# A change to a kernel

A Trainium2 kernel in Tile for eight cores. Each change is traced through the code before it is run; then its result is given, and at the end why.

## The inputs

From the reference program:

~~~python
kernel_name = 'mk_prb_d1_jaxref_r8_a6505d'
~~~

The reference program's inputs, by name, type and shape, before any split over the cores:

~~~text
L0_attn_x: bfloat16 [2, 2048, 128]
L0_attn_Wq: bfloat16 [128, 128]
L0_attn_Wk: bfloat16 [128, 128]
L0_attn_Wv: bfloat16 [128, 128]
L0_attn_Wo: bfloat16 [128, 128]
L0_attn_Wf: bfloat16 [16, 128]
L0_attn_delta: bfloat16 [16]
L0_attn_norm_weight: bfloat16 [128]
L0_ffn_Wr: bfloat16 [8, 128]
L0_ffn_W1: bfloat16 [8, 512, 128]
L0_ffn_W2: bfloat16 [8, 128, 512]
L0_ffn_W3: bfloat16 [8, 512, 128]
~~~

## The kernel

This version passes the check below.

~~~python
import numpy as np
import ml_dtypes
from concourse import mybir, bass
AF = mybir.ActivationFunctionType
ALU = mybir.AluOpType
AX = mybir.AxisListType
F32, BF, F16 = mybir.dt.float32, mybir.dt.bfloat16, mybir.dt.float16
ACT = mybir.EngineType.Activation
ALLC = [list(range(8))]
def input_shard_spec():
    e8 = ("core_a", "core_b", "hbm")
    return {
        "L0_attn_x": ("core_a", ("core_b", "hbm"), None),
        "L0_ffn_W1": (e8, None, None),
        "L0_ffn_W2": (e8, None, None),
        "L0_ffn_W3": (e8, None, None),
    }
def _tables():
    p = np.arange(128)
    c = np.arange(128)
    i = np.arange(32)
    same = (p[:, None] // 32) == (c[None] // 32)
    b = {}
    b["SU"] = same & (p[:, None] > c[None])
    b["TRI"] = same & (p[:, None] <= c[None])
    b["triS"] = (p[:, None] < c[None])
    b["BD"] = (p[:, None] // 8 == c[None] // 8)
    b["BM"] = ((p % 32 // 8)[:, None] == (i // 8)[None])
    b["NEG"] = np.where(i[None] < (p % 32)[:, None], -30000.0, 0.0)
    b["code"] = np.tile(8.0 - np.arange(1, 8), 4)[None].repeat(128, 0)
    b["M16"] = np.repeat((p % 32)[:, None] <= i[None], 16, axis=1)
    off, o, tabs = {}, 0, []
    for t in (b,):
        o = 0
        for k, v in t.items():
            off[k] = (len(tabs), o, o + v.shape[1])
            o += v.shape[1]
        tabs.append(np.concatenate([np.asarray(v, np.float32) for v in t.values()], 1).astype(ml_dtypes.bfloat16))
    g = np.zeros((8, 128, 8), np.float32)
    for r in range(8):
        for q in range(8):
            g[r, :, q] = float(q // 4 == r // 4 and q < r)
    return tabs, off, g
class _Sched:
    LAT = {"PE": 240, "DVE": 140, "ACT": 160, "POOL": 140, "SP": 100, "DMA": 0}
    def __init__(self, banks):
        self.ops, self.wr, self.banks = [], {}, banks
    def op(self, eng, fn, r=(), w=(), ps=(), t0=0, lat=None, pri=0, after=()):
        eng = eng if isinstance(eng, dict) else dict([eng])
        i = len(self.ops)
        deps = set(after)
        for k in r:
            deps |= set(self.wr[k])
        for k in w:
            self.wr.setdefault(k, []).append(i)
        self.ops.append(dict(i=i, eng=eng, fn=fn, deps=deps, ps=tuple(ps), t0=t0, lat=lat, pri=pri))
        return i
    def run(self):
        ops = self.ops
        succ = [[] for _ in ops]
        for o in ops:
            for d in o["deps"]:
                succ[d].append(o["i"])
        rank = [0] * len(ops)
        for o in reversed(ops):
            d = min(o["eng"].values())
            rank[o["i"]] = o["pri"] + d + max([rank[k] + 100 for k in succ[o["i"]]], default=0)
        users = {}
        for o in ops:
            for p in o["ps"]:
                users.setdefault(p, set()).add(o["i"])
        free = {}
        bank = [0.0] * self.banks
        held = {}
        start, end, eng_of = {}, {}, {}
        left = {o["i"]: len(o["deps"]) for o in ops}
        todo = {o["i"] for o in ops if not o["deps"]}
        order = []
        while todo:
            best = None
            for i in todo:
                o = ops[i]
                need = [p for p in o["ps"] if p not in held]
                avail = sorted(bank)
                if len(need) > len(avail):
                    continue
                tb = avail[len(need) - 1] if need else 0
                for e, d in o["eng"].items():
                    t = max(free.get(e, 0), o["t0"], tb)
                    for k in o["deps"]:
                        l = ops[k]["lat"]
                        if l is None:
                            l = self.LAT[eng_of[k]]
                        if e == "PE" and eng_of[k] == "PE":
                            l = 0
                        t = max(t, end[k] + l)
                    key = (t, -rank[i], t + d, i)
                    if best is None or key < best[0]:
                        best = (key, i, e, t, d, need)
            assert best is not None, "no bank"
            _, i, e, t, d, need = best
            todo.discard(i)
            o = ops[i]
            start[i], end[i], eng_of[i] = t, t + d, e
            free[e] = t + d
            for p in need:
                bank.sort()
                bank.pop(0)
                held[p] = True
            for p in o["ps"]:
                users[p].discard(i)
                held[p] = max(held[p] if held[p] is not True else 0, t + d + 100)
                if not users[p]:
                    bank.append(held[p])
            order.append((t, i))
            for k in succ[i]:
                left[k] -= 1
                if not left[k]:
                    todo.add(k)
        assert len(order) == len(ops)
        for _, i in sorted(order):
            ops[i]["fn"](eng_of[i])
        return max(end.values()), start, end, eng_of
def kernel(tc, ins, outs):
    nc = tc.nc
    out = outs[0]
    x = ins["L0_attn_x"]
    tabs, off, gt = _tables()
    tbd = nc.inline_tensor(tabs[0], name="ctab_b")
    gtd = nc.inline_tensor(gt, name="ctab_g")
    def act_set(k):
        return nc.scalar.add_instruction(mybir.InstLoadActFuncSet(
            name=nc.get_next_instruction_name(), act_func_set_id=k, engine=ACT, ins=[], outs=[]))
    with (
        tc.sbuf_pool(name="wrk", bufs=1) as wp,
        tc.psum_pool(name="mm", bufs=8) as pm,
        tc.manual_schedule(),
    ):
        sc_ = _Sched(8)
        op = sc_.op
        ENG = {"DVE": nc.vector, "ACT": nc.scalar, "POOL": nc.gpsimd, "PE": nc.tensor, "SP": nc.sync}
        pst = {}
        def ps(name, shape=(128, 512), dt=F32):
            if name not in pst:
                pst[name] = pm.tile(list(shape), dt, name="mmt", tag="mm")
            return pst[name]
        def sb(name, shape, dt=BF):
            return wp.tile(list(shape), dt, name=name)
        def V(n, k=1.0):
            return ("DVE", 62 + n * 1.042 * k)
        def cp(e, o, i):
            (nc.scalar.copy if e == "ACT" else ENG[e].tensor_copy)(o, i)
        def evac(n):
            return {"ACT": 52 + n * 0.833, "DVE": 65 + n * 1.042}
        def mmc(n, cnt=1):
            return ("PE", cnt * max(n / 2.2 + 3, 27))
        xm = sb("xm", [128, 4, 128])
        w1n, w3n = sb("w1n", [128, 4, 128]), sb("w3n", [128, 4, 128])
        w2n = sb("w2n", [128, 512])
        wa = sb("wa", [128, 4, 128])
        wr, wf = sb("wr", [8, 128]), sb("wf", [16, 128])
        ctb = sb("ctb", [128, tabs[0].shape[1]])
        drow, nw = sb("drow", [1, 16]), sb("nw", [128, 1])
        gate = sb("gate", [128, 8], F32)
        def load(name, dst, src, t):
            op(("SP", 20), lambda e: nc.sync.dma_start(out=dst, in_=src), w=[name], t0=0, lat=t, pri=10 ** 6)
        load("xm", xm[:], x[0].rearrange("(p c) d -> p c d", c=4), 2650)
        load("w1n", w1n[:], ins["L0_ffn_W1"][0].rearrange("(p f) d -> p f d", f=4), 3000)
        load("w3n", w3n[:], ins["L0_ffn_W3"][0].rearrange("(p f) d -> p f d", f=4), 3400)
        load("w2n", w2n[:], ins["L0_ffn_W2"][0], 3750)
        load("wa2", wa[:, 2], ins["L0_attn_Wv"][:, :], 4000)
        load("wa1", wa[:, 1], ins["L0_attn_Wk"][:, :], 4350)
        load("ctb", ctb[:], tbd[:, :], 5300)
        load("wa0", wa[:, 0], ins["L0_attn_Wq"][:, :], 5500)
        load("wa3", wa[:, 3], ins["L0_attn_Wo"][:, :], 5900)
        def ldgate(e):
            pid = nc.sync.partition_id()
            nc.sync.dma_start(out=gate[:], in_=gtd[bass.ds(pid, 1)].rearrange("o p r -> (o p) r"))
        op(("SP", 20), ldgate, w=["gate"], lat=6500, pri=10 ** 6)
        def C(k):
            t, a, b = off[k]
            return ctb[:, a:b]
        op(("ACT", 1283), lambda e: act_set(6), w=["set6"], pri=10 ** 6)
        ident = sb("ident", [128, 128])
        ones = sb("ones", [128, 128])
        zrow = sb("zrow", [128, 512])
        op(("DVE", 150), lambda e: nc.vector.memset(ones[:], 1.0), w=["ones"], pri=10 ** 6)
        op(("DVE", 200), lambda e: nc.vector.memset(zrow[:], 0.0), w=["zrow"], pri=10 ** 6)
        op(("POOL", 250), lambda e: nc.gpsimd.affine_select(ident[:], ones[:], pattern=[[1, 128]], base=0, channel_multiplier=-1, compare_op=ALU.is_equal, fill=0.0), r=["ones"], w=["ident"], pri=10 ** 6)
        for n, d, s_ in (("wr", wr[:], ins["L0_ffn_Wr"][:, :]), ("wf", wf[:], ins["L0_attn_Wf"][:, :]),
                         ("drow", drow[:], ins["L0_attn_delta"][:].rearrange("(o h) -> o h", o=1)),
                         ("nw", nw[:], ins["L0_attn_norm_weight"][:].rearrange("(p o) -> p o", o=1))):
            op(("POOL", 500), lambda e, d=d, s_=s_: nc.gpsimd.dma_start(out=d, in_=s_), w=[n], lat=1700, pri=10 ** 5)
        def ms(name, t, v, d, eng="DVE", pri=5000):
            op((eng, d), lambda e: ENG[e].memset(t, v), w=[name], pri=pri)
        ohp = sb("ohp", [128, 49])
        ms("ohp0", ohp[:], 0.0, 60)
        ab = sb("ab", [128, 32, 16], F32)
        ms("ab0", ab[:, :, 0:1], 0.0, 45)
        z16 = sb("z16", [128, 16], F32)
        ms("z16", z16[:], 0.0, 30)
        apb = sb("apb", [128, 16])
        ms("apb0", apb[:, 0:1], 1.0, 20)
        ab8 = sb("ab8", [128, 32, 8], F32)
        ms("ab80", ab8[:, :, 0:1], 0.0, 45)
        vs = sb("vs", [128, 4, 4, 128])
        ms("vs0", vs[:], 0.0, 600)
        vb = sb("vb", [128, 16, 4, 4, 8])
        ms("vb0", vb[:], 0.0, 600)
        wkx = sb("wkx", [128, 4, 4, 4, 8])
        ms("wkx0", wkx[:], 0.0, 200)
        Wb = sb("Wb", [128, 128, 16])
        ms("Wb0", Wb[:], 0.0, 1735, "POOL", 0)
        iot = sb("iot", [128, 896], F16)
        op(("POOL", 820), lambda e: nc.gpsimd.iota(iot[:], pattern=[[1, 896]], base=0, channel_multiplier=0, allow_small_or_imprecise_dtypes=True), w=["iot"])
        negp = sb("negp", [128, 1], F16)
        op(("POOL", 100), lambda e: nc.gpsimd.iota(negp[:], pattern=[[0, 1]], base=0, channel_multiplier=-1, allow_small_or_imprecise_dtypes=True), w=["negp"])
        id16 = sb("id16", [128, 128], F16)
        op(("POOL", 230), lambda e: nc.gpsimd.tensor_copy(id16[:], ident[:]), r=["ident"], w=["id16"])
        for k in range(5):
            op(("PE", 430), lambda e, k=k: nc.tensor.matmul(ps("warm")[:], lhsT=zrow[:, 0:128], rhs=zrow[:], start=True, stop=True), r=["zrow"], w=[f"warm{k}"], ps=["warm"], pri=10 ** 6 - k)
        xT = sb("xT", [128, 4, 128])
        op(("PE", 430), lambda e: [nc.tensor.transpose(ps("xT", (128, 4, 128), BF)[:, c], xm[:, c], ident[:]) for c in range(4)], r=["xm", "ident"], w=["xTp"], ps=["xT"])
        op(evac(512), lambda e: cp(e, xT[:], ps("xT")[:]), r=["xTp"], w=["xT"], ps=["xT"])
        st6 = sb("st6", [128, 4, 6], F32)
        mv = sb("mv", [128, 4, 2], F32)
        for c in range(4):
            op(("DVE", 202), lambda e, c=c: nc.vector.bn_stats(st6[:, c], xm[:, c]), r=["xm"], w=[f"st{c}"])
        for c in range(4):
            op(("DVE", 75), lambda e, c=c: nc.vector.bn_aggr(mv[:, c], st6[:, c]), r=[f"st{c}"], w=["mv"])
        rstd = sb("rstd", [128, 4], F32)
        rs1 = sb("rs1", [128, 4], F32)
        rs2 = sb("rs2", [128, 4], F32)
        op(("DVE", 70), lambda e: nc.vector.tensor_scalar(rs1[:], mv[:, :, 1], 1e-5, None, op0=ALU.add), r=["mv"], w=["rs1"])
        op(("ACT", 97), lambda e: nc.scalar.activation(rs2[:], rs1[:], AF.Ln), r=["rs1", "set6"], w=["rs2"])
        op(("ACT", 97), lambda e: nc.scalar.activation(rstd[:], rs2[:], AF.Exp, scale=-0.5), r=["rs2"], w=["rstd"])
        wm1, wm2 = sb("wm1", [8, 1], F32), sb("wm2", [8, 1], F32)
        wrc, whi, wlo = sb("wrc", [8, 128], F32), sb("whi", [8, 128]), sb("wlo", [8, 128])
        op(V(128), lambda e: nc.vector.tensor_reduce(wm1[:], wr[:], axis=AX.X, op=ALU.add), r=["wr"], w=["wm1"])
        op(V(1), lambda e: nc.vector.tensor_scalar(wm2[:], wm1[:], 1.0 / 128.0, None, op0=ALU.mult), r=["wm1"], w=["wm2"])
        op(V(128), lambda e: nc.vector.tensor_scalar(wrc[:], wr[:], wm2[:], None, op0=ALU.subtract), r=["wm2"], w=["wrc"])
        op(V(64), lambda e: nc.vector.tensor_copy(whi[:], wrc[:]), r=["wrc"], w=["whi"])
        op(V(128), lambda e: nc.vector.tensor_tensor(wlo[:], wrc[:], whi[:], op=ALU.subtract), r=["wrc", "whi"], w=["wlo"])
        wsT = sb("wsT", [128, 32])
        wfT = wsT[:, 0:16]
        def t_ws(e):
            t = ps("ws", (128, 32), BF)
            nc.tensor.transpose(t[:, 0:16], wf[:], ident[0:16, 0:16])
            nc.tensor.transpose(t[:, 16:24], whi[:], ident[0:8, 0:8])
            nc.tensor.transpose(t[:, 24:32], wlo[:], ident[0:8, 0:8])
        op(("PE", 200), t_ws, r=["wf", "whi", "wlo", "ident"], w=["wsp"], ps=["ws"])
        op(evac(32), lambda e: cp(e, wsT[:], ps("ws")[:]), r=["wsp"], w=["wsT"], ps=["ws"])
        wown = sb("wown", [128, 4, 384])
        wall = sb("wall", [128, 4, 8, 384])
        def t_w(f):
            def go(e):
                t = ps(f"tw{f}", (128, 3, 128), BF)
                nc.tensor.transpose(t[:, 0], w1n[:, f], ident[:])
                nc.tensor.transpose(t[:, 1], w3n[:, f], ident[:])
                nc.tensor.transpose(t[:, 2], w2n[:].rearrange("d (p f) -> d f p", f=4)[:, f], ident[:])
            return go
        for f in range(4):
            op(("PE", 320), t_w(f), r=["w1n", "w3n", "w2n", "ident"], w=[f"tw{f}"], ps=[f"tw{f}"], pri=8000 if f == 0 else 0)
            op({"ACT": 371, "DVE": 330}, lambda e, f=f: cp(e, wown[:, f].rearrange("p (k c) -> p k c", k=3), ps(f"tw{f}")[:]), r=[f"tw{f}"], w=[f"wown{f}"], ps=[f"tw{f}"], pri=8000 if f == 0 else 0)
        colw = tc.collective(replica_groups=ALLC, shared_outs=[wall[:]], sems=4)
        st = {}
        def bcw(f):
            def go(e):
                if f == 0:
                    st["cw"] = colw.__enter__()
                cc = st["cw"]
                inc = cc.remote_dma_broadcast_einops(wall[:, f], wown[:, f], remote_sem=cc.sems[f], repeat="R p c -> S p R c")
                cc.wait_inc(cc.sems[f], inc, acquire=[wall[:, f]])
                if f == 3:
                    colw.__exit__(None, None, None)
            return go
        for f in range(4):
            op(("POOL", 80), bcw(f), r=[f"wown{f}"] + ([f"bc{f-1}"] if f else []), w=[f"bc{f}"], lat=0, pri=10 ** 5 - f)
            op(("DMA", 2250), lambda e: None, r=[f"bc{f}"], w=[f"wall{f}"], lat=1300 if f == 0 else 500, t0=0)
        xn = sb("xn", [128, 4, 128])
        xnT = sb("xnT", [128, 512])
        for c in range(4):
            op(V(128, 1.2), lambda e, c=c: nc.vector.tensor_scalar(xn[:, c], xm[:, c], mv[:, c, 0:1], rstd[:, c:c + 1], op0=ALU.subtract, op1=ALU.mult), r=["mv", "rstd", "xm"], w=[f"xn{c}"])
            op(("PE", 107), lambda e, c=c: nc.tensor.transpose(ps(f"xnT{c//2}", (128, 2, 128), BF)[:, c % 2], xn[:, c], ident[:]), r=[f"xn{c}"], w=[f"xnTp{c//2}"], ps=[f"xnT{c//2}"])
        for k in range(2):
            op(evac(256), lambda e, k=k: cp(e, xnT[:].rearrange("d (p c) -> d c p", c=4)[:, 2 * k:2 * k + 2], ps(f"xnT{k}")[:]), r=[f"xnTp{k}"], w=["xnT"], ps=[f"xnT{k}"])
        xns = ["xn0", "xn1", "xn2", "xn3"]
        waT = sb("waT", [128, 3, 128])
        nwf = sb("nwf", [128, 1], F32)
        woT = sb("woT", [128, 128])
        wvf = sb("wvf", [128, 4, 36])
        for k in range(4):
            op(("PE", 107), lambda e, k=k: nc.tensor.transpose(ps(f"wa{k}", (128, 128), BF)[:], wa[:, k], ident[:]), r=[f"wa{k}", "ident"], w=[f"waTp{k}"], ps=[f"wa{k}"])
        op(evac(128), lambda e: cp(e, wvf[:, :, 0:32].rearrange("d h (r v) -> d h r v", r=4), ps("wa2")[:].rearrange("d (r h v) -> d h r v", r=4, h=4)), r=["waTp2"], w=["wvf"], ps=["wa2"])
        op(evac(16), lambda e: cp(e, wvf[:, :, 32:36], wfT.rearrange("d (r h) -> d h r", r=4)), r=["wsT"], w=["wvf"])
        for k in (1, 2, 0):
            op(evac(128), lambda e, k=k: cp(e, waT[:, k], ps(f"wa{k}")[:]), r=[f"waTp{k}"], w=[f"waT{k}"], ps=[f"wa{k}"])
        op(V(1), lambda e: nc.vector.tensor_copy(nwf[:], nw[:]), r=["nw"], w=["nwf"])
        op(V(128), lambda e: nc.vector.tensor_scalar(woT[:], ps("wa3")[:], nwf[:], None, op0=ALU.mult), r=["waTp3", "nwf"], w=["woT"], ps=["wa3"])
        for h in range(4):
            op(("POOL", 150), lambda e, h=h: nc.gpsimd.tensor_copy(wkx[:, h, :, h], waT[:, 1].rearrange("d (r h v) -> d h r v", r=4, h=4)[:, h]), r=["waT1", "wkx0"], w=["wkx"])
        dl = sb("dl", [128, 20], F32)
        def t_dl(e):
            t = ps("dl", (128, 20))
            nc.tensor.matmul(t[:, 0:16], lhsT=ones[0:1, :], rhs=drow[:], start=True, stop=True, skip_group_check=True)
            for h in range(4):
                nc.tensor.matmul(t[32 * h:32 * h + 32, 16:20], lhsT=ones[0:1, 0:32], rhs=drow[:].rearrange("o (r h) -> o h r", h=4)[:, h],
                                 start=True, stop=True, skip_group_check=True)
        op(("PE", 300), t_dl, r=["ones", "drow"], w=["dlp"], ps=["dl"])
        op(V(20), lambda e: nc.vector.tensor_copy(dl[:], ps("dl")[:]), r=["dlp"], w=["dl"], ps=["dl"])
        op(("PE", 120), lambda e: [nc.tensor.matmul(ps("zn", (128, 4, 16))[:, c], lhsT=xnT[:, 128 * c:128 * c + 128], rhs=wfT, start=True, stop=True) for c in range(4)],
           r=["xnT", "wsT"], w=["znp"], ps=["zn"])
        for k in range(2):
            op(("PE", 32 * 30 + 100), lambda e, k=k: [nc.tensor.matmul(ps(f"vz{k}", (128, 8, 36))[32 * h:32 * h + 32, s], lhsT=xnT[:, 256 * k + 32 * s:256 * k + 32 * s + 32], rhs=wvf[:, h], start=True, stop=True, skip_group_check=True)
                                                for s in range(8) for h in range(4)], r=["xnT", "wvf"], w=[f"vzp{k}"], ps=[f"vz{k}"])
        z = sb("z", [128, 128], F32)
        op(V(64), lambda e: nc.vector.tensor_tensor(z[:, 64:128].rearrange("p (c h) -> p c h", c=4), ps("zn")[:], dl[:, 0:16].unsqueeze(1).to_broadcast([128, 4, 16]), op=ALU.add), r=["znp", "dl"], w=["z"], ps=["zn"])
        for k in range(2):
            op(V(32), lambda e, k=k: nc.vector.tensor_tensor(z[:, 32 * k:32 * k + 32].rearrange("p (s r) -> p s r", r=4), ps(f"vz{k}")[:, :, 32:36], dl[:, 16:20].unsqueeze(1).to_broadcast([128, 8, 4]), op=ALU.add), r=[f"vzp{k}", "dl"], w=["z"], ps=[f"vz{k}"])
        la, lb, lc = sb("la", [128, 128], F32), sb("lb", [128, 128], F32), sb("lc", [128, 128], F32)
        op(("ACT", 200), lambda e: nc.scalar.activation(la[:], z[:], AF.Abs), r=["z"], w=["la"])
        op(("ACT", 200), lambda e: nc.scalar.activation(lb[:], la[:], AF.Exp, scale=-1.0), r=["la"], w=["lb"])
        op(("ACT", 200), lambda e: nc.scalar.activation(lc[:], lb[:], AF.Ln, bias=1.0), r=["lb"], w=["lc"])
        lf = sb("lf", [128, 128])
        op(V(128), lambda e: nc.vector.scalar_tensor_tensor(lf[:], z[:], 0.0, lc[:], op0=ALU.min, op1=ALU.subtract), r=["lc", "z"], w=["lf"])
        vc = sb("vc", [128, 16, 4, 8])
        for k in range(2):
            op(evac(256), lambda e, k=k: cp(e, vc[:, 8 * k:8 * k + 8], ps(f"vz{k}")[:, :, 0:32].rearrange("p s (r v) -> p s r v", r=4)), r=[f"vzp{k}"], w=["vc"], ps=[f"vz{k}"])
        for h in range(4):
            op(("POOL", 550), lambda e, h=h: nc.gpsimd.tensor_copy(vb[32 * h:32 * h + 32, :, :, h], vc[32 * h:32 * h + 32]), r=["vc", "vb0"], w=["vb"])
        lf8 = sb("lf8", [128, 4, 128])
        op(("POOL", 550), lambda e: nc.gpsimd.tensor_copy(lf8[:].rearrange("p c (h d) -> p (c h) d", d=8), lf[:, 64:128].unsqueeze(2).to_broadcast([128, 64, 8])), r=["lf"], w=["lf8"])
        op(mmc(64), lambda e: nc.tensor.matmul(ps("ex", (128, 64))[:], lhsT=C("SU"), rhs=lf[:, 64:128], start=True, stop=True), r=["lf", "ctb"], w=["exp"], ps=["ex"])
        ex = sb("ex", [128, 64])
        op(("ACT", 105), lambda e: nc.scalar.activation(ex[:], ps("ex")[:], AF.Exp), r=["exp"], w=["ex"], ps=["ex"])
        LF = sb("LF", [128, 32, 64])
        op(("DVE", 1135), lambda e: nc.vector.tensor_tensor(
            LF[:].rearrange("p i (a b) -> p i a b", a=4),
            lf[:, 0:64].rearrange("p (a b) -> p a b", a=4).unsqueeze(1).to_broadcast([128, 32, 4, 16]),
            C("M16").rearrange("p (i b) -> p i b", i=32).unsqueeze(2).to_broadcast([128, 32, 4, 16]), op=ALU.mult), r=["lf", "ctb"], w=["LF"])
        LFv = LF[:].rearrange("p i (s r) -> p r s i", r=4)
        eL = sb("eL", [128, 512])
        a16 = sb("a16", [128, 16], F32)
        op(mmc(128, 4), lambda e: [nc.tensor.matmul(ps("eL")[:, 128 * c:128 * c + 128], lhsT=lf8[:, c], rhs=C("TRI"), start=True, stop=True) for c in range(4)], r=["lf8", "ctb"], w=["eLp"], ps=["eL"])
        op(("ACT", 65), lambda e: nc.scalar.activation(a16[:], ps("eL")[:].rearrange("p (s i) -> p s i", i=32)[:, :, 31], AF.Exp), r=["eLp"], w=["a16"], ps=["eL"])
        op(("ACT", 478), lambda e: nc.scalar.activation(eL[:], ps("eL")[:], AF.Exp), r=["eLp"], w=["eL"], ps=["eL"])
        op(("POOL", 523), lambda e: nc.gpsimd.tensor_copy(ab[:, :, 1:16], a16[:, 1:16].unsqueeze(1).to_broadcast([128, 32, 15])), r=["a16", "ab0"], w=["ab"])
        E = [sb(f"E{r}", [128, 512]) for r in range(4)]
        def mmE(r):
            def go(e):
                t = ps(f"E{r}", (128, 16, 32))
                nc.tensor.matmul(t[:], lhsT=ident[:], rhs=C("NEG").unsqueeze(1).to_broadcast([128, 16, 32]), start=True, stop=False)
                nc.tensor.matmul(t[:], lhsT=C("SU"), rhs=LFv[:, r], start=False, stop=True)
            return go
        for r in range(4):
            op(mmc(512, 2), mmE(r), r=["LF", "ctb", "ident"], w=[f"Ep{r}"], ps=[f"E{r}"])
            op(("ACT", 478), lambda e, r=r: nc.scalar.activation(E[r][:], ps(f"E{r}")[:].rearrange("p s i -> p (s i)"), AF.Exp), r=[f"Ep{r}"], w=[f"E{r}"], ps=[f"E{r}"])
        op(("ACT", 1283), lambda e: act_set(18), r=["E0", "E1", "E2", "E3", "eL", "a16", "ex", "rstd", "lc"], w=["set18"], lat=0)
        op(mmc(128, 4), lambda e: [nc.tensor.matmul(ps("kp", (128, 4, 128))[:, c], lhsT=xnT[:, 128 * c:128 * c + 128], rhs=waT[:, 1], start=True, stop=True) for c in range(4)], r=["xnT", "waT1"], w=["kp"], ps=["kp"])
        kn, kd, vn = sb("kn", [128, 4, 128]), sb("kd", [128, 4, 128]), sb("vn", [128, 4, 128])
        op(("ACT", 478), lambda e: nc.scalar.activation(kn[:], ps("kp")[:], AF.Silu), r=["kp", "set18"], w=["kn"], ps=["kp"])
        op(("DVE", 602), lambda e: nc.vector.tensor_tensor(kd[:].rearrange("p c (h d) -> p (c h) d", d=8), kn[:].rearrange("p c (h d) -> p (c h) d", d=8),
                                                           ex[:].unsqueeze(2).to_broadcast([128, 64, 8]), op=ALU.mult), r=["kn", "ex"], w=["kd"])
        op(mmc(128, 4), lambda e: [nc.tensor.matmul(ps("vp", (128, 4, 128))[:, c], lhsT=xnT[:, 128 * c:128 * c + 128], rhs=waT[:, 2], start=True, stop=True) for c in range(4)], r=["xnT", "waT2"], w=["vp"], ps=["vp"])
        op(evac(512), lambda e: cp(e, vn[:], ps("vp")[:]), r=["vp"], w=["vn"], ps=["vp"])
        for u in range(4):
            op(("POOL", 550) if u >= 2 else ("DVE", 202), lambda e, u=u: ENG[e].tensor_copy(vs[32 * u:32 * u + 32, u], vn[32 * u:32 * u + 32]), r=["vn", "vs0"], w=["vs"])
        qT = sb("qT", [128, 512])
        op(mmc(512), lambda e: nc.tensor.matmul(ps("qp")[:], lhsT=waT[:, 0], rhs=xnT[:], start=True, stop=True), r=["xnT", "waT0"], w=["qp"], ps=["qp"])
        op(("ACT", 478), lambda e: nc.scalar.activation(qT[:], ps("qp")[:], AF.Silu), r=["qp", "set18"], w=["qT"], ps=["qp"])
        kx = sb("kx", [128, 16, 4, 32])
        for h in range(4):
            op(mmc(512), lambda e, h=h: nc.tensor.matmul(ps(f"kx{h}")[:], lhsT=wkx[:, h].rearrange("d r h v -> d (r h v)"), rhs=xnT[:], start=True, stop=True), r=["wkx", "xnT", "Ep3"], w=[f"kxp{h}"], ps=[f"kx{h}"])
            op(("ACT", 478), lambda e, h=h: nc.scalar.activation(kx[:, :, h], ps(f"kx{h}")[:].rearrange("p (s i) -> p s i", i=32), AF.Silu), r=[f"kxp{h}", "set18"], w=["kx"], ps=[f"kx{h}"])
        op(mmc(128, 16), lambda e: [nc.tensor.matmul(ps("U", (128, 32, 16))[32 * r:32 * r + 32, :, 4 * c:4 * c + 4].rearrange("p v s -> p s v"),
                                                     lhsT=kd[:, c, 32 * r:32 * r + 32], rhs=vs[:, :, c, 32 * r:32 * r + 32],
                                                     start=True, stop=True, skip_group_check=True) for c in range(4) for r in range(4)], r=["kd", "vs"], w=["Up"], ps=["U"])
        Um = sb("Um", [128, 32, 16], F32)
        op(V(512), lambda e: nc.vector.tensor_tensor(Um[:], ps("U")[:], C("BM").unsqueeze(2).to_broadcast([128, 32, 16]), op=ALU.mult), r=["Up", "ctb"], w=["Um"], ps=["U"])
        S = sb("S", [128, 32, 16])
        op(("DVE", 1116), lambda e: nc.vector.tensor_tensor_scan(S[:].rearrange("p v s -> p (v s)"), ab[:].rearrange("p v s -> p (v s)"), Um[:].rearrange("p v s -> p (v s)"), 0.0, op0=ALU.mult, op1=ALU.add), r=["Um", "ab"], w=["S"])
        ap16 = sb("ap16", [128, 16], F32)
        op(V(32), lambda e: nc.vector.tensor_tensor_scan(ap16[:], a16[:], z16[:], 1.0, op0=ALU.mult, op1=ALU.add), r=["a16", "z16"], w=["ap16"])
        snd = sb("snd", [128, 33], F32)
        op(V(1), lambda e: nc.vector.tensor_copy(snd[:, 32:33], ap16[:, 15:16]), r=["ap16"], w=["snd"])
        op(V(32), lambda e: nc.vector.tensor_copy(snd[:, 0:32], S[:, :, 15]), r=["S"], w=["snd"])
        sts = sb("sts", [128, 8, 33], F32)
        def bcs(e):
            with tc.collective(replica_groups=ALLC, shared_outs=[sts[:]], sems=1) as cc:
                inc = cc.remote_dma_broadcast_einops(sts[:], snd[:], remote_sem=cc.sems[0], repeat="R p c -> S p R c")
                cc.wait_inc(cc.sems[0], inc, acquire=[sts[:]])
        op(("POOL", 80), bcs, r=["snd", "bc3"], w=["bcs"], lat=2500, pri=10 ** 5)
        for r in range(4):
            op(("POOL", 550), lambda e, r=r: nc.gpsimd.tensor_copy(Wb[32 * r:32 * r + 32, 32 * r:32 * r + 32], S[32 * r:32 * r + 32]), r=["S", "Wb0"], w=["Wb"])
        qt = sb("qt", [128, 16, 32])
        op(V(512, 0.5), lambda e: nc.vector.tensor_tensor(qt[:].rearrange("p s i -> p (s i)"), qT[:], eL[:], op=ALU.mult), r=["qT", "eL"], w=["qt"])
        op(V(16), lambda e: nc.vector.tensor_copy(apb[:, 1:16], ap16[:, 0:15]), r=["ap16", "apb0"], w=["apb"])
        qc = sb("qc", [128, 16, 32])
        op(("POOL", 1000), lambda e: nc.gpsimd.tensor_tensor(qc[:], qt[:], apb[:].unsqueeze(2).to_broadcast([128, 16, 32]), op=ALU.mult), r=["qt", "apb"], w=["qc"])
        def mmlg(e):
            t = ps("lg", (128, 4, 8))
            for c in range(4):
                nc.tensor.matmul(t[:, c], lhsT=xT[:, c], rhs=wsT[:, 16:24], start=True, stop=False)
                nc.tensor.matmul(t[:, c], lhsT=xT[:, c], rhs=wsT[:, 24:32], start=False, stop=True)
        op(mmc(8, 8), mmlg, r=["xT", "wsT"], w=["lgp"], ps=["lg"])
        lg, lm = sb("lg", [128, 4, 8], F32), sb("lm", [128, 4], F32)
        oh0, oh1 = sb("oh0", [128, 4, 7], F32), sb("oh1", [128, 4, 7], F32)
        em = sb("em", [128, 4], F32)
        oh = ohp[:, 21:49].rearrange("p (c e) -> p c e", c=4)
        code = C("code").rearrange("p (c e) -> p c e", c=4)
        def b7(t):
            return t[:].unsqueeze(2).to_broadcast([128, 4, 7])
        op(V(32), lambda e: nc.vector.tensor_tensor(lg[:], ps("lg")[:], rstd[:].unsqueeze(2).to_broadcast([128, 4, 8]), op=ALU.mult), r=["lgp", "rstd"], w=["lg"], ps=["lg"])
        op(V(28), lambda e: nc.vector.tensor_reduce(lm[:], lg[:, :, 1:8], axis=AX.X, op=ALU.max), r=["lg"], w=["lm"])
        op(V(28), lambda e: nc.vector.tensor_tensor(oh0[:], lg[:, :, 1:8], b7(lm), op=ALU.is_equal), r=["lm", "lg"], w=["oh0"])
        op(V(28), lambda e: nc.vector.tensor_tensor(oh1[:], oh0[:], code, op=ALU.mult), r=["oh0", "ctb"], w=["oh1"])
        op(V(28), lambda e: nc.vector.tensor_reduce(em[:], oh1[:], axis=AX.X, op=ALU.max), r=["oh1"], w=["em"])
        op(V(28), lambda e: nc.vector.tensor_tensor(oh, code, b7(em), op=ALU.is_equal), r=["em", "ohp0"], w=["oh"])
        def mmrk(e):
            t = ps("rk", (128, 28))
            nc.tensor.matmul(t[:], lhsT=C("triS"), rhs=ohp[:, 21:49], start=True, stop=False)
            for k in range(1, 4):
                nc.tensor.matmul(t[:], lhsT=ones[:], rhs=ohp[:, 21 - 7 * k:49 - 7 * k], start=False, stop=(k == 3))
        op(mmc(28, 4), mmrk, r=["oh", "ohp0", "ones", "ctb"], w=["rkp"], ps=["rk"])
        rk28, rk = sb("rk28", [128, 4, 7], F32), sb("rk", [128, 4], F32)
        s1, s2, bad, slot = (sb(n, [128, 4], F32) for n in ("s1", "s2", "bad", "slot"))
        slh = sb("slh", [128, 4], F16)
        op(V(28), lambda e: nc.vector.tensor_tensor(rk28[:], ps("rk")[:].rearrange("p (c e) -> p c e", c=4), oh, op=ALU.mult), r=["rkp", "oh"], w=["rk28"], ps=["rk"])
        op(V(28), lambda e: nc.vector.tensor_reduce(rk[:], rk28[:], axis=AX.X, op=ALU.add), r=["rk28"], w=["rk"])
        op(V(4), lambda e: nc.vector.tensor_scalar(s1[:], em[:], -128.0, 896.0, op0=ALU.mult, op1=ALU.add), r=["em"], w=["s1"])
        op(V(4), lambda e: nc.vector.tensor_scalar(bad[:], rk[:], 127.5, 4096.0, op0=ALU.is_gt, op1=ALU.mult), r=["rk"], w=["bad"])
        op(V(4), lambda e: nc.vector.tensor_tensor(s2[:], s1[:], rk[:], op=ALU.add), r=["rk", "s1"], w=["s2"])
        op(V(4), lambda e: nc.vector.tensor_tensor(slot[:], s2[:], bad[:], op=ALU.add), r=["s2", "bad"], w=["slot"])
        op(V(4), lambda e: nc.vector.tensor_tensor(slh[:], s2[:], bad[:], op=ALU.add), r=["s2", "bad"], w=["slh"])
        gd, gth, g0, gr = (sb(n, [128, 4], F32) for n in ("gd", "gth", "g0", "gr"))
        op(V(4), lambda e: nc.vector.tensor_tensor(gd[:], lg[:, :, 0], lm[:], op=ALU.subtract), r=["lg", "lm"], w=["gd"])
        op(("ACT", 97), lambda e: nc.scalar.activation(gth[:], gd[:], AF.Tanh, scale=0.5), r=["gd", "set18"], w=["gth"])
        op(V(4), lambda e: nc.vector.tensor_scalar(gr[:], gth[:], -0.5, 0.5, op0=ALU.mult, op1=ALU.add), r=["gth"], w=["gr"])
        op(V(4), lambda e: nc.vector.tensor_scalar(g0[:], gth[:], 0.5, 0.5, op0=ALU.mult, op1=ALU.add), r=["gth"], w=["g0"])
        G = sb("G", [128, 4, 896])
        xg = sb("xg", [128, 896])
        for c in range(4):
            op(("DVE", 363), lambda e, c=c: nc.vector.tensor_scalar(G[:, c], iot[:], slot[:, c:c + 1], None, op0=ALU.is_equal), r=["slot", "iot"], w=[f"G{c}"])
            for k in range(2):
                op(mmc(448), lambda e, c=c, k=k: nc.tensor.matmul(ps(f"xg{k}", (128, 448))[:], lhsT=xn[:, c], rhs=G[:, c, 448 * k:448 * k + 448], start=(c == 0), stop=(c == 3)),
                   r=[f"xn{c}", f"G{c}"] + ([f"xgp{k}"] if c else []), w=[f"xgp{k}"], ps=[f"xg{k}"])
        for k in range(2):
            op(evac(448), lambda e, k=k: cp(e, xg[:, 448 * k:448 * k + 448], ps(f"xg{k}")[:]), r=[f"xgp{k}"], w=["xg"], ps=[f"xg{k}"])
        def mmsr(e):
            t = ps("sr")
            nc.tensor.matmul(t[:], lhsT=id16[:], rhs=negp[:].to_broadcast([128, 512]), start=True, stop=False, skip_group_check=True)
            for c in range(4):
                nc.tensor.matmul(t[:, 128 * c:128 * c + 128], lhsT=slh[:, c:c + 1].to_broadcast([128, 128]), rhs=id16[:], start=False, stop=True, skip_group_check=True)
        op(mmc(512, 2), mmsr, r=["slh", "id16", "negp"], w=["srp"], ps=["sr"])
        srow = sb("srow", [128, 512], F16)
        op(evac(512), lambda e: cp(e, srow[:], ps("sr")[:]), r=["srp"], w=["srow"], ps=["sr"])
        GT = sb("GT", [128, 7, 512])
        for e_ in range(7):
            op(("DVE", 202), lambda e, k=e_: nc.vector.tensor_scalar(GT[:, k], srow[:], 128.0 * k, None, op0=ALU.is_equal), r=["srow"], w=[f"GT{e_ // 4}"])
        def w1(f, e):
            return wall[:, f, e, 0:128]
        def w3(f, e):
            return wall[:, f, e, 128:256]
        def w2(f, e):
            return wall[:, f, e, 256:384]
        sls = []
        ES = ((0,), (1, 2, 3, 4), (5, 6, 7))
        def ffn(f, g):
            es = ES[g]
            n = 512 if g == 0 else 128 * len(es)
            nm = f"{f}_{g}"
            s_, h_ = sb("sl" + nm, [128, n]), sb("hh" + nm, [128, n])
            xin = ["xnT"] if g == 0 else ["xg"]
            def up(which, wfn):
                def go(e):
                    t = ps(which + nm, (128, n))
                    if g == 0:
                        nc.tensor.matmul(t[:], lhsT=wfn(f, 0), rhs=xnT[:], start=True, stop=True)
                    else:
                        for j, ex_ in enumerate(es):
                            nc.tensor.matmul(t[:, 128 * j:128 * j + 128], lhsT=wfn(f, ex_), rhs=xg[:, 128 * ex_ - 128:128 * ex_], start=True, stop=True, skip_group_check=True)
                return go
            d = mmc(512) if g == 0 else mmc(128, len(es))
            op(d, up("a", w1), r=xin + [f"wall{f}", "Ep3"], w=["a" + nm], ps=["a" + nm, "b" + nm])
            op(d, up("b", w3), r=xin + [f"wall{f}", "a" + nm], w=["b" + nm], ps=["b" + nm])
            op(("ACT", 52 + 0.833 * n), lambda e: nc.scalar.activation(s_[:], ps("a" + nm)[:], AF.Silu), r=["a" + nm, "set18"], w=["sl" + nm], ps=["a" + nm])
            op(V(n), lambda e: nc.vector.tensor_tensor(h_[:], ps("b" + nm)[:], s_[:], op=ALU.mult), r=["b" + nm, "sl" + nm], w=["hh" + nm], ps=["b" + nm])
            sls.append("sl" + nm)
            def down(e):
                y = ps(f"y{g}", (128, 4, 128))
                for j in range(n // 128):
                    l = h_[:].rearrange("p (q c) -> p c q", c=4)[:, j] if g == 0 else h_[:, 128 * j:128 * j + 128]
                    nc.tensor.matmul(y[:, j], lhsT=l, rhs=w2(f, es[0] if g == 0 else es[j]), start=(f == 0 and j == 0), stop=(f == 3), skip_group_check=True)
            op(mmc(128, n // 128), down, r=["hh" + nm] + ([f"y{g}_{f-1}"] if f else []), w=[f"y{g}_{f}"], ps=[f"y{g}"])
        for f in range(4):
            for g in range(3):
                ffn(f, g)
        Pm = [sb(f"P{r}", [128, 512]) for r in range(4)]
        for r in range(4):
            op(("PE", 16 * 30 + 100), lambda e, r=r: [nc.tensor.matmul(ps(f"A{r}")[:, 32 * s:32 * s + 32], lhsT=kx[32 * r:32 * r + 32, s].rearrange("p h i -> p (h i)"), rhs=qT[32 * r:32 * r + 32, 32 * s:32 * s + 32],
                                                            start=True, stop=True, skip_group_check=True) for s in range(16)], r=["kx", "qT"], w=[f"A{r}"], ps=[f"A{r}"])
            op(V(512), lambda e, r=r: nc.vector.tensor_tensor(Pm[r][:], ps(f"A{r}")[:], E[r][:], op=ALU.mult), r=[f"A{r}", f"E{r}"], w=[f"P{r}"], ps=[f"A{r}"])
        def oT():
            return ps("oT")
        op(mmc(512), lambda e: nc.tensor.matmul(oT()[:], lhsT=zrow[0:1, 0:128], rhs=zrow[0:1, :], start=True, stop=False, skip_group_check=True), r=["zrow", "P0"], w=["oTz"], ps=["oT"])
        for r in range(4):
            op(("PE", 16 * 30 + 100), lambda e, r=r: [nc.tensor.matmul(oT()[32 * r:32 * r + 32, 32 * s:32 * s + 32], lhsT=vb[:, s, r].rearrange("p h d -> p (h d)"), rhs=Pm[r][:, 32 * s:32 * s + 32],
                                                            start=False, stop=False, skip_group_check=True) for s in range(16)], r=[f"P{r}", "vb", "oTz"], w=["oTa"], ps=["oT"])
        op(("PE", 15 * 30 + 100), lambda e: [nc.tensor.matmul(oT()[:, 32 * s:32 * s + 32], lhsT=Wb[:, :, s - 1], rhs=qt[:, s], start=False, stop=False, skip_group_check=True) for s in range(1, 16)],
           r=["Wb", "qt", "oTz"], w=["oTa"], ps=["oT"])
        gm = sb("gm", [128, 8], F32)
        sg, sc = sb("sg", [128, 32, 8], F32), sb("sc", [128, 32, 8], F32)
        Sd = sb("Sd", [128, 128])
        op(V(8), lambda e: nc.vector.scalar_tensor_tensor(gm[:], sts[:, :, 32], -1.0, gate[:], op0=ALU.add, op1=ALU.mult), r=["bcs", "gate"], w=["gm"])
        op(("DVE", 185), lambda e: nc.vector.tensor_scalar(ab8[:, :, 1:8], gm[:, 1:8].unsqueeze(1).to_broadcast([128, 32, 7]), 1.0, None, op0=ALU.add), r=["gm", "ab80"], w=["ab8"])
        op(("DVE", 335), lambda e: nc.vector.tensor_tensor(sg[:], sts[:, :, 0:32].rearrange("p r v -> p v r"), gate[:].unsqueeze(1).to_broadcast([128, 32, 8]), op=ALU.mult), r=["bcs", "gate"], w=["sg"])
        op(("DVE", 582), lambda e: nc.vector.tensor_tensor_scan(sc[:].rearrange("p v r -> p (v r)"), ab8[:].rearrange("p v r -> p (v r)"), sg[:].rearrange("p v r -> p (v r)"), 0.0, op0=ALU.mult, op1=ALU.add), r=["ab8", "sg"], w=["sc"])
        op(("DVE", 202), lambda e: nc.vector.tensor_tensor(Sd[:].rearrange("p (r v) -> p r v", r=4), sc[:, :, 7].unsqueeze(1).to_broadcast([128, 4, 32]),
                                                           C("BD").rearrange("p (r v) -> p r v", r=4), op=ALU.mult), r=["sc", "ctb"], w=["Sd"])
        op(mmc(512), lambda e: nc.tensor.matmul(oT()[:], lhsT=Sd[:], rhs=qc[:].rearrange("p s i -> p (s i)"), start=False, stop=True, skip_group_check=True), r=["Sd", "qc", "oTa", "oTz"], w=["oT"], ps=["oT"])
        ob, o2 = sb("ob", [128, 512]), sb("o2", [128, 512])
        op(evac(512), lambda e: cp(e, ob[:], oT()[:]), r=["oT"], w=["ob"], ps=["oT"])
        op(("ACT", 478), lambda e: nc.scalar.activation(o2[:], oT()[:], AF.Square), r=["oT"], w=["o2"], ps=["oT"])
        op(mmc(4, 4), lambda e: [nc.tensor.matmul(ps("ssq", (128, 4))[:, c:c + 1], lhsT=o2[:].rearrange("p (q c) -> p c q", c=4)[:, c], rhs=ones[:, 0:1], start=True, stop=True, skip_group_check=True) for c in range(4)],
           r=["o2", "ones"], w=["ssq"], ps=["ssq"])
        r1, r2, rr = (sb(n, [128, 4], F32) for n in ("r1", "r2", "rr"))
        op(V(4), lambda e: nc.vector.tensor_scalar(r1[:], ps("ssq")[:], 1.0 / 128.0, 1e-6, op0=ALU.mult, op1=ALU.add), r=["ssq"], w=["r1"], ps=["ssq"])
        op(mmc(128, 4), lambda e: [nc.tensor.matmul(ps("at", (128, 4, 128))[:, c], lhsT=ob[:].rearrange("p (q c) -> p c q", c=4)[:, c], rhs=woT[:], start=True, stop=True, skip_group_check=True) for c in range(4)],
           r=["ob", "woT"], w=["at"], ps=["at"])
        op(("ACT", 1283), lambda e: act_set(6), r=sls + ["kx", "kn", "qT", "gth"], w=["set6b"], lat=0)
        op(("ACT", 97), lambda e: nc.scalar.activation(r2[:], r1[:], AF.Ln), r=["r1", "set6b"], w=["r2"])
        op(("ACT", 97), lambda e: nc.scalar.activation(rr[:], r2[:], AF.Exp, scale=-0.5), r=["r2"], w=["rr"])
        a0, a1 = sb("a0", [128, 4, 128], F32), sb("a1", [128, 4, 128], F32)
        res = sb("res", [128, 512])
        ys = sb("ys", [128, 7, 128])
        op(evac(512), lambda e: cp(e, ys[:, 0:4], ps("y1")[:]), r=["y1_3"], w=["ys0"], ps=["y1"])
        op(evac(384), lambda e: cp(e, ys[:, 4:7], ps("y2")[:, 0:3]), r=["y2_3"], w=["ys1"], ps=["y2"])
        for k, es in enumerate(((0, 1, 2, 3), (4, 5, 6))):
            op(mmc(128, 4 * len(es)), lambda e, es=es: [nc.tensor.matmul(ps("yc", (128, 4, 128))[:, c], lhsT=GT[:, ee, 128 * c:128 * c + 128], rhs=ys[:, ee], start=(ee == 0 and c == 0), stop=(ee == 6), skip_group_check=True)
                                             for ee in es for c in range(4)], r=[f"GT{k}", f"ys{k}"] + (["yc0"] if k else []), w=[f"yc{k}"], ps=["yc"])
        for c in range(4):
            op(("DVE", 263), lambda e, c=c: nc.vector.scalar_tensor_tensor(a0[:, c], ps("y0")[:, c], g0[:, c:c + 1], xm[:, c], op0=ALU.mult, op1=ALU.add), r=["y0_3", "g0"], w=[f"a0{c}"], ps=["y0"])
            op(("DVE", 263), lambda e, c=c: nc.vector.scalar_tensor_tensor(a1[:, c], ps("at")[:, c], rr[:, c:c + 1], a0[:, c], op0=ALU.mult, op1=ALU.add), r=["at", "rr", f"a0{c}"], w=[f"a1{c}"], ps=["at"])
            op(("DVE", 263), lambda e, c=c: nc.vector.scalar_tensor_tensor(res[:, 128 * c:128 * c + 128], ps("yc")[:, c], gr[:, c:c + 1], a1[:, c], op0=ALU.mult, op1=ALU.add), r=["yc0", "yc1", "gr", f"a1{c}"], w=["res"], ps=["yc"])
        every = sb("every", [128, 8, 512])
        def bco(e):
            with tc.collective(replica_groups=ALLC, shared_outs=[every[:]], sems=1) as cc:
                inc = cc.remote_dma_broadcast_einops(every[:], res[:], remote_sem=cc.sems[0], repeat="R p c -> S p R c")
                cc.wait_inc(cc.sems[0], inc, acquire=[every[:]])
        op(("POOL", 80), bco, r=["res", "bcs"], w=["every"], lat=4000)
        ov = out[:, :, :].rearrange("b (q p c) d -> p (b q) (c d)", q=4, c=4)
        op(("SP", 50), lambda e: nc.sync.dma_start(out=ov[:, 0:4], in_=every[:, 0:4]), r=["every"])
        op(("SP", 50), lambda e: nc.sync.dma_start(out=ov[:, 4:8], in_=every[:, 4:8]), r=["every"])
        span = sc_.run()
~~~

## The check

Each version is built for the chip and then run in the instruction-level simulator with its race detector on. The run must end, and the outputs must be finite and agree with the reference within bounds. A version can fail by a data race, a semaphore race, a deadlock, NaN or inf, wrong values, a read of memory that it has not written, or a refusal by the build. The simulator fills memory that was never written with NaN and refuses most reads of bytes that still belong to an earlier tile. Tile gives a tile its slot at its first write; tiles of one tag take their slots in the order in which the code first writes them, while other ready work may be reordered; a deadlock over slots is found when the kernel is built.

## Change 1, to the kernel above

~~~diff
--- before.py
+++ after.py
@@ -1,11 +1,13 @@
 import numpy as np
 import ml_dtypes
 from concourse import mybir, bass
+from concourse.replica_groups import get_cc_xor_peer_info
 AF = mybir.ActivationFunctionType
 ALU = mybir.AluOpType
 AX = mybir.AxisListType
 F32, BF, F16 = mybir.dt.float32, mybir.dt.bfloat16, mybir.dt.float16
 ACT = mybir.EngineType.Activation
+POOL = mybir.EngineType.Pool
 ALLC = [list(range(8))]
 def input_shard_spec():
     e8 = ("core_a", "core_b", "hbm")
@@ -162,8 +164,10 @@
         ctb = sb("ctb", [128, tabs[0].shape[1]])
         drow, nw = sb("drow", [1, 16]), sb("nw", [128, 1])
         gate = sb("gate", [128, 8], F32)
+        nload = []
         def load(name, dst, src, t):
-            op(("SP", 20), lambda e: nc.sync.dma_start(out=dst, in_=src), w=[name], t0=0, lat=t, pri=10 ** 6)
+            nload.append(name)
+            op(("SP", 20), lambda e: nc.sync.dma_start(out=dst, in_=src), w=[name], t0=0, lat=t, pri=10 ** 8 - 10 ** 6 * len(nload))
         load("xm", xm[:], x[0].rearrange("(p c) d -> p c d", c=4), 2650)
         load("w1n", w1n[:], ins["L0_ffn_W1"][0].rearrange("(p f) d -> p f d", f=4), 3000)
         load("w3n", w3n[:], ins["L0_ffn_W3"][0].rearrange("(p f) d -> p f d", f=4), 3400)
@@ -543,12 +547,21 @@
             op(("DVE", 263), lambda e, c=c: nc.vector.scalar_tensor_tensor(a1[:, c], ps("at")[:, c], rr[:, c:c + 1], a0[:, c], op0=ALU.mult, op1=ALU.add), r=["at", "rr", f"a0{c}"], w=[f"a1{c}"], ps=["at"])
             op(("DVE", 263), lambda e, c=c: nc.vector.scalar_tensor_tensor(res[:, 128 * c:128 * c + 128], ps("yc")[:, c], gr[:, c:c + 1], a1[:, c], op0=ALU.mult, op1=ALU.add), r=["yc0", "yc1", "gr", f"a1{c}"], w=["res"], ps=["yc"])
         every = sb("every", [128, 8, 512])
-        def bco(e):
+        def gather(e):
             with tc.collective(replica_groups=ALLC, shared_outs=[every[:]], sems=1) as cc:
-                inc = cc.remote_dma_broadcast_einops(every[:], res[:], remote_sem=cc.sems[0], repeat="R p c -> S p R c")
-                cc.wait_inc(cc.sems[0], inc, acquire=[every[:]])
-        op(("POOL", 80), bco, r=["res", "bcs"], w=["every"], lat=4000)
+                for arm in tc.SwitchCoreId([POOL]):
+                    rank = arm.logical % 8
+                    if rank:
+                        peer = get_cc_xor_peer_info(arm.logical, rank, node_id_4=arm.node_id_4)
+                        cc.remote_dma(every[:, rank], res[:], remote_sem=cc.sems[0], pid=peer.peer_pid,
+                                      routing_id=peer.peer_routing_id, dma_engine_mask=peer.peer_dma_mask)
+                    else:
+                        cc.wait_entry_barrier(synchronizes=[every[:]])
+                        inc = sum(bin(get_cc_xor_peer_info(arm.logical + r, r, node_id_4=arm.node_id_4).peer_dma_mask).count("1") for r in range(1, 8))
+                        cc.wait_inc(cc.sems[0], inc, acquire=[every[:]])
+        op(("POOL", 80), gather, r=["res", "bcs"], w=["every"], lat=4000)
         ov = out[:, :, :].rearrange("b (q p c) d -> p (b q) (c d)", q=4, c=4)
-        op(("SP", 50), lambda e: nc.sync.dma_start(out=ov[:, 0:4], in_=every[:, 0:4]), r=["every"])
+        op(("SP", 50), lambda e: nc.sync.dma_start(out=ov[:, 0:1], in_=res[:].unsqueeze(1)), r=["res"])
+        op(("SP", 50), lambda e: nc.sync.dma_start(out=ov[:, 1:4], in_=every[:, 1:4]), r=["every"])
         op(("SP", 50), lambda e: nc.sync.dma_start(out=ov[:, 4:8], in_=every[:, 4:8]), r=["every"])
         span = sc_.run()
~~~

### Trace

1. The diff in order.
 - Imports add `get_cc_xor_peer_info` and `POOL = mybir.EngineType.Pool`.
 - `load` gains a list `nload`. Its priority becomes `10 ** 8 - 10 ** 6 * len(nload)`, which touches the SP issue order of nine input loads.
 - `bco` becomes `gather`. The broadcast into `every[:]` [128, 8, 512] is replaced by per-core arms on Pool, with `remote_dma` into `every[:, rank]`, one semaphore and a wait in one arm.
 - The output store of slots 0:4 is split. Slot 0 now comes from `res`, slots 1:4 come from `every`, and slots 4:8 are unchanged.

2. Load priority. `nload.append(name)` runs before the `op` call, so `xm` gets 99000000, `w1n` 98000000, and the ninth load, `wa3`, 91000000. `ldgate` keeps 10 ** 6. Could a load now follow one of its readers? Each reader names its load in `r` and is emitted at a later model time. For example, `xTp` names `xm`, and `run` sorts by start time, so a dependent op starts after its producer's end plus latency. Destinations are distinct tiles or, for the four loads into `wa`, distinct slices of it. The reorder changes timing only.

3. Some readers of `xm` do not name it, such as the `a0` ops with `r=["y0_3", "g0"]`. Does the new order expose them? `g0` descends from `rstd`, which descends from `mv` and the `bn_stats` ops that name `xm`. The load is therefore emitted first, and Tile tracks the real access.

4. Queue order on Pool. `gather` names `res` and `bcs`, and `bcs` names `bc3`. The three collectives are emitted as weights, state, gather on every core, because the schedule is the same Python computation for all eight. No cross-core inversion of collectives appears.

5. Arms of `gather`, by hand.
 - Core 1: `rank = 1`, and the XOR peer of 1 with 1 is 0. It writes core 0's `every[:, 1]`.
 - Core 4: `rank = 4`, 4 xor 4 = 0, slot 4.
 - Core 7: `rank = 7`, 7 xor 7 = 0, slot 7.
 - Core 0: `rank = 0`. It sends nothing, calls `wait_entry_barrier` and then waits.
 Source and destination are each [128, 512] bf16, so shapes match.

6. Does core 0's wait count match what arrives? `inc` sums the bits of `peer_dma_mask` for `arm.logical + r, r` with r from 1 to 7. Those are the same arguments as the senders use on cores 1 to 7. Each sender passes that mask as `dma_engine_mask`, so every sender contributes its own mask's count. One total that needs all seven arrivals cannot be met early by a subset. How increments are scaled inside `remote_dma` is not printed, nor is whether a sender waits for the receiver's entry. The formula is consistent with one increment per participating engine.

7. Is `res` stable while it is being sent? It is written only by the last four DVE ops. `gather` and the slot 0 store only read it, and two reads do not conflict. DMA from SBUF is legal.

8. Store on core 0. `res[:].unsqueeze(1)` is [128, 1, 512], matching `ov[:, 0:1]`. Core 0's own share is slot 0 of the old gather, so the substitution is correct there. Slots 1:4 and 4:8 read bytes that arrived under the acquired wait. The three DRAM ranges 0:1, 1:4 and 4:8 are disjoint and cover all eight. Core 0's output is complete.

9. Store on core 1. The stores are outside `SwitchCoreId`, so every core issues all three. Who writes core 1's `every[:, 1:4]`? Its own arm writes core 0's memory. Cores 2 to 7 also address core 0, and no arm targets core 1. The only naming of `every` before the stores is `shared_outs` and the arms. There is no memset of `every`.

10. The same question for core 5 and core 7: their `every` also receives nothing. Slot `rank` is written remotely on core 0, not locally. The store `ov[:, 4:8]` from `every[:, 4:8]` reads 128 × 4 × 512 elements with no producer on that core, and `ov[:, 1:4]` does likewise. The old broadcast, with `repeat="R p c -> S p R c"`, filled all eight slots on all eight cores. That fill is removed for seven of them.

11. Could another tile's data or an earlier write cover these bytes? Pool `wrk` has `bufs=1` and `every` has its own name, so nothing fills it beforehand. The bytes are in their unwritten state, which the simulator holds as NaN.

12. Do the other cores also write a wrong slot 0? Core 1's `res` is its own token share, stored at `ov[:, 0:1]`, which belongs to core 0's share. If its output is compared, this slot is wrong too. The printed lines do not say whether only core 0's output is compared. If only that output counts, and a plain DMA of unwritten bytes is tolerated elsewhere, core 0's path in steps 5 to 8 holds.

13. Weighing. Load order, arm targets, wait total and core 0's stores all close. What stays open is the read of `every` on cores 1 to 7, which have no writer on any schedule. The forecast is a read of never-written memory, showing as NaN if it is caught only at the outputs. The main doubt is that the change is consistent with a result taken from core 0 alone. A hang from the entry handshake is a smaller possibility.

Verdict before the run: it reads memory that it has not written, or goes out of bounds (chance of passing: 45 in 100).

### Result

The version read memory that it had not written, or went out of bounds.

~~~text
concourse.bass_interp.WorkerFailure: Worker process crashed during simulation: 2 (exit code 1), 4 (exit code 1), 5 (exit code 1), 6 (exit code 1), 7 (exit code 1)
Worker 2 raised RuntimeError: Attempt to read data for sbuf tensor every_237 (id: 141) accessed memory that's uninitialized
(The other workers' errors are in this exception's `raised`, and on stderr.)
~~~

## Trying a fix

Steps 9 and 10 found this: worker 2's message names `every_237`, read uninitialized, and five workers crashed, none of them core 0. Only core 0 receives slots, so the patch runs the stores only there; its receiving arm is where the data and the wait already stand.

~~~diff
--- before.py
+++ after.py
@@ -560,8 +560,8 @@
                         inc = sum(bin(get_cc_xor_peer_info(arm.logical + r, r, node_id_4=arm.node_id_4).peer_dma_mask).count("1") for r in range(1, 8))
                         cc.wait_inc(cc.sems[0], inc, acquire=[every[:]])
+                        nc.gpsimd.dma_start(out=ov[:, 0:1], in_=res[:].unsqueeze(1))
+                        nc.gpsimd.dma_start(out=ov[:, 1:4], in_=every[:, 1:4])
+                        nc.gpsimd.dma_start(out=ov[:, 4:8], in_=every[:, 4:8])
         op(("POOL", 80), gather, r=["res", "bcs"], w=["every"], lat=4000)
         ov = out[:, :, :].rearrange("b (q p c) d -> p (b q) (c d)", q=4, c=4)
-        op(("SP", 50), lambda e: nc.sync.dma_start(out=ov[:, 0:1], in_=res[:].unsqueeze(1)), r=["res"])
-        op(("SP", 50), lambda e: nc.sync.dma_start(out=ov[:, 1:4], in_=every[:, 1:4]), r=["every"])
-        op(("SP", 50), lambda e: nc.sync.dma_start(out=ov[:, 4:8], in_=every[:, 4:8]), r=["every"])
         span = sc_.run()
~~~

The three stores now stand in core 0's Pool arm after its `wait_inc`, so its reads of `every` wait for that arm's count and the seven senders read nothing of `every`. The main risk is that the check also compares the outputs of cores 1 to 7, which now write none. A smaller risk is an increment total that does not match the arrivals, which the first fault may have hidden. Chance of passing: 58 in 100.

The patched version passed the check.

The run confirms that the fault was the read of `every` on cores 1 to 7 by two of the three stores: with all three stores in core 0's arm, the check passes. It also shows that the check does not need the outputs of cores 1 to 7, which now write none. The patched version was not run on a chip. The patch cures the fault. It gives up the SP queue for the stores, and the slot 0 store, which needed only `res`, is now issued in the gather's arm on Pool.

## Why change 1 failed

The rule comes from the message and the check: in the simulator, unwritten SBUF may not be read by a DMA store such as these. The removed broadcast with `repeat="R p c -> S p R c"` had filled all eight slots on every core, and that gave the stores from `every` their bytes. The declared wait does not protect cores 1 to 7: after the join a reader waits for the largest total over the arms, the join pads the other arms up to it, and a count supplies no bytes. On a chip those cores would store leftover bytes in their own outputs, while core 0's path is the same.

The trace in hindsight. The forecast was right; steps 9 and 10 decided it. Step 2 is false where it says that each reader names its load in `r`: the `a0` ops read `xm` without naming it, as step 3 says, and the order holds there through the chain to `g0`. Step 5 is false where it says that core 0 "calls `wait_entry_barrier` and then waits": `wait_inc` without `block_collective=True` executes nothing, and the later reads of `every` wait for the count. The patched version keeps the same arms and `inc`, so its pass settles, in the simulator, the count left open in step 6 and the entry-handshake doubt of step 13. It also settles whose output step 12 left open: those of cores 1 to 7 are not needed. The wrong slot 0 that step 12 found on those cores is gone, since they no longer store at all.

To carry over. When an all-core broadcast is replaced by sends to one core, list every read of the gathered buffer that still runs on all cores and name who writes those bytes on each core that no longer receives.
